# A change to a kernel

A Trainium2 kernel in Tile for eight cores. Each change is traced through the code before it is run; then its result is given, and at the end why.

## The inputs

From the reference program:

~~~python
kernel_name = 'mk_prb_d1_jaxref_r4_d2ff12'
_drawn_inputs = setup_float32
def setup_float32(seed: int=0):
    np.random.seed(seed)
    _w = jnp.asarray
    def _L0_attn_setup():
        import jax, jax.numpy as jnp
        import numpy as np
        B, S, E, H = (2, 512, 256, 16)
        D = E // H
        NEG_INF = -1e+30
        def alibi_slopes(n_head):
            return jnp.asarray([2.0 ** (-8.0 * (i + 1) / n_head) for i in range(n_head)], dtype=jnp.float32)
        key = jax.random.key(0)
        ks = jax.random.split(key, 5)
        scale = 0.02
        return {'x': jax.random.normal(ks[0], (B, S, E), dtype=jnp.float32), 'W_kqv': jax.random.normal(ks[1], (E, 3 * E), dtype=jnp.float32) * scale, 'b_kqv': jnp.zeros((3 * E,), dtype=jnp.float32), 'W_proj': jax.random.normal(ks[2], (E, E), dtype=jnp.float32) * scale, 'b_proj': jnp.zeros((E,), dtype=jnp.float32), 'slopes': alibi_slopes(H)}
    _L0_attn_in = _L0_attn_setup()
    def _L0_ffn_setup():
        import jax, jax.numpy as jnp
        import numpy as np
        key = jax.random.key(0)
        k0, k1, k2, k3 = jax.random.split(key, 4)
        B, S, D, F, E = (8, 512, 256, 512, 8)
        x = jax.random.normal(k0, (B, S, D), dtype=jnp.float32)
        Wg = jax.random.normal(k1, (D, E), dtype=jnp.float32) * 0.02
        W1 = jax.random.normal(k2, (E, D, F), dtype=jnp.float32) * 0.02
        W2 = jax.random.normal(k3, (E, F, D), dtype=jnp.float32) * 0.02
        return {'x': x, 'Wg': Wg, 'W1': W1, 'W2': W2}
    _L0_ffn_in = _L0_ffn_setup()
    _d = {'L0_attn_x': _L0_attn_in['x'], 'L0_attn_W_kqv': _L0_attn_in['W_kqv'], 'L0_attn_b_kqv': _L0_attn_in['b_kqv'], 'L0_attn_W_proj': _L0_attn_in['W_proj'], 'L0_attn_b_proj': _L0_attn_in['b_proj'], 'L0_attn_slopes': _L0_attn_in['slopes'], 'L0_ffn_Wg': _L0_ffn_in['Wg'], 'L0_ffn_W1': _L0_ffn_in['W1'], 'L0_ffn_W2': _L0_ffn_in['W2']}
    _x0 = _d['L0_attn_x']
    _d['L0_attn_x'] = jax.random.normal(jax.random.fold_in(jax.random.key(0), 1), (8, 512, 256), dtype=_x0.dtype)
    del _x0
    return _d
def setup_float32(seed=0):
    import zlib
    import numpy as np
    out = dict(_drawn_inputs(seed))
    spreads = {'L0_attn_b_kqv': (0.0, 0.278), 'L0_attn_b_proj': (0.0, 0.1)}
    factors = {'L0_ffn_Wg': 4.0, 'L0_ffn_W1': 3.803, 'L0_ffn_W2': 3.721, 'L0_attn_slopes': 2.909}
    for name, (base, spread) in spreads.items():
        noise = np.random.default_rng([zlib.crc32(name.encode()), seed]).standard_normal(out[name].shape)
        drawn = base * np.exp(spread * noise) if base else spread * noise
        out[name] = jnp.asarray(drawn.astype(out[name].dtype))
    for name, factor in factors.items():
        out[name] = (out[name] * factor).astype(out[name].dtype)
    return out
def setup_inputs():
    return {k: jnp.asarray(v).astype(jnp.bfloat16) for k, v in setup_float32(0).items()}
~~~

## The kernel

This version passes the check below.

~~~python
import numpy as np
import ml_dtypes
import concourse.bass as bass
import concourse.tile as tile
from concourse import mybir
from concourse.libnrt import PhysicalAddress
from concourse.replica_groups import get_dma_mask_from_physical, logical_to_physical_core_id
BF = mybir.dt.bfloat16
F16 = mybir.dt.float16
F32 = mybir.dt.float32
OP = mybir.AluOpType
ACT = mybir.ActivationFunctionType
AX = mybir.AxisListType
ENG = mybir.EngineType
GROUPS = [list(range(8))]
S, D, H, HD, E, F = 512, 256, 16, 16, 8, 512
TT = 4
NLIN = 4
CAP = 64
PIECES = [(0, 0, 128), (1, 0, 128), (2, 0, 64), (2, 64, 128), (3, 0, 64), (3, 64, 128)]
TWO_ONES = float(np.array([0x3F803F80], np.uint32).view(np.float32)[0])
def input_shard_spec():
    return {"L0_attn_x": (("core_a", "core_b", "hbm"), None, None)}
def _search_tables():
    lows = [0.0] + [2.0 ** e for e in (-110, -94, -78, -62, -46, -30, -14)] + [2.0 ** e for e in range(-8, 0)]
    lin = [lo >= 2.0 ** -8 for lo in lows]
    base = np.array(lows)
    sl = np.array([lo if l else 0.0 for lo, l in zip(lows, lin)])
    sg = np.array([0.0 if l else (lo or 2.0 ** -126) for lo, l in zip(lows, lin)])
    k = np.arange(128) % 16
    thr0 = base[k]
    f = base[None, :] + sl[None, :] * k[:, None] / 16 + sg[None, :] * (2.0 ** k[:, None] - 1)
    first = np.diff(f, axis=1, prepend=0.0)
    d = lambda v: np.tile(np.diff(v, prepend=0.0), (128, 1))
    kap = k[:, None] / 16.0
    j = np.arange(16)[None, :]
    tab_l = np.where(j == 0, kap / 16, 1 / 16.0)
    pw = np.where(j == 0, 1.0, 2.0 ** (j - 1.0))
    tab_g = np.where(j == 0, kap, pw * (1 + kap))
    w_l = np.where(j == 0, 1 / 16.0, 0.0) + 0 * kap
    w_g = pw + 0 * kap
    rows = np.stack([np.full((128, 16), 16.0 ** -(r + 1)) for r in range(NLIN)], axis=1).reshape(128, -1)
    cw = np.stack([16.0 ** -(r + 1) * (-k - 1 + k / 16.0) for r in range(NLIN)], axis=1)
    pad = np.stack([(np.arange(128) % 32 // 16) != g % 2 for g in range(4)], axis=1)
    return np.concatenate([thr0[:, None], first, d(base), d(sl), d(sg), tab_l, tab_g, w_l, w_g, rows, cw, pad, pad * 1e-20], axis=1)
def _consts():
    bf = ml_dtypes.bfloat16
    p = np.arange(128)
    ident = np.eye(128)
    upper = (p[:, None] < p[None, :]).astype(np.float32)
    i = np.arange(512)
    blk = (i % 128) * 14 // 128
    first = np.array([-(-128 * r // 14) for r in range(1, 14)])
    mk = np.zeros((128, 512))
    for h in range(4):
        mk[32 * h + 16] = (i // 256) * 256
        mk[32 * h + 17] = i % 256
        mk[32 * h + 18] = 1.0
        for r in range(13):
            mk[32 * h + 19 + r] = blk == r + 1
    cq = np.zeros((128, 512))
    for h in range(4):
        cq[32 * h:32 * h + 18] = 1.0
        cq[32 * h + 18] = -i
        for r in range(13):
            cq[32 * h + 19 + r] = np.where(i % 128 < first[r], -30000.0, 0.0)
    cb = np.concatenate([ident, upper, np.ones((128, 128)), mk, cq], axis=1).astype(bf)
    aug = np.zeros((1, 545), np.float32)
    aug[0, 0:512] = np.tile(np.arange(32) > 18, 16)
    aug[0, 512:544] = np.tile(np.arange(8) * 256.0, 4)
    aug[0, 544] = 1.0
    k = p % 16
    code = np.stack([256.0 * (2 * c + p // 64) + p % 64 for c in range(4)], axis=1)
    tie = np.tile(1.0 - np.arange(8) * 2.0 ** -22, (128, 4))
    cf = np.concatenate([ident, code, tie, _search_tables()], axis=1).astype(np.float32)
    oneh = np.concatenate([k[:, None] == np.arange(16)[None, :], (k == 0)[:, None] * 0 + 64.0], axis=1)
    s = np.arange(512)
    iota = np.tile(256.0 * (s // 64) + s % 64, (128, 1))
    ch = np.concatenate([iota, oneh], axis=1).astype(np.float16)
    return cb, aug.astype(bf), cf, ch
def kernel(tc: tile.TileContext, ins: dict, outs: list) -> None:
    nc = tc.nc
    x = ins["L0_attn_x"]
    wkqv, bkqv = ins["L0_attn_W_kqv"], ins["L0_attn_b_kqv"]
    wproj, bproj = ins["L0_attn_W_proj"], ins["L0_attn_b_proj"]
    slopes = ins["L0_attn_slopes"]
    wg, w1, w2 = ins["L0_ffn_Wg"], ins["L0_ffn_W1"], ins["L0_ffn_W2"]
    out = outs[0]
    V, A, G, T, SY = nc.vector, nc.scalar, nc.gpsimd, nc.tensor, nc.sync
    cb_np, aug_np, cf_np, ch_np = _consts()
    cb_d, aug_d, cf_d, ch_d = (nc.inline_tensor(a, n) for a, n in ((cb_np, "cbt"), (aug_np, "augt"), (cf_np, "cft"), (ch_np, "cht")))
    with (
        tc.sbuf_pool(name="c", bufs=1) as cp,
        tc.sbuf_pool(name="pt", bufs=10) as ptp,
        tc.sbuf_pool(name="hp", bufs=1) as hpool,
        tc.sbuf_pool(name="sm", bufs=2) as smp,
        tc.psum_pool(name="pa", bufs=2) as pa,
        tc.psum_pool(name="pv", bufs=1) as pv,
        tc.psum_pool(name="pm", bufs=1) as pm,
        tc.manual_schedule(),
    ):
        x_sb = cp.tile([128, TT, D], BF, name="x_sb")
        xr = x[0].rearrange("(t p) d -> p t d", p=128)
        SY.dma_start(out=x_sb[:, 0:2], in_=xr[:, 0:2])
        cb = cp.tile([128, 1408], BF, name="cb")
        A.dma_start(out=cb[:, 0:128], in_=cb_d[:, 0:128])
        SY.dma_start(out=x_sb[:, 2:4], in_=xr[:, 2:4])
        wg_sb = cp.tile([128, 2, E], BF, name="wg_sb")
        A.dma_start(out=wg_sb[:], in_=wg.rearrange("(k p) n -> p k n", p=128))
        wk_sb = cp.tile([128, 2, 768], BF, name="wk_sb")
        SY.dma_start(out=wk_sb[:, :, 0:512], in_=wkqv.rearrange("(k p) n -> p k n", p=128)[:, :, 0:512])
        A.preload_act_table_set("natural_log_exp_and_others")
        aug = cp.tile([1, 545], BF, name="aug")
        SY.dma_start(out=aug[:], in_=aug_d[:])
        augq = aug[:, 0:512].rearrange("p (h c) -> p h c", c=32)
        slp = cp.tile([1, H], BF, name="slp")
        SY.dma_start(out=slp[:], in_=slopes[:].unsqueeze(0))
        bq = cp.tile([1, H, HD], BF, name="bq")
        SY.dma_start(out=bq[:], in_=bkqv[256:512].rearrange("(a h c) -> a h c", a=1, c=16))
        SY.dma_start(out=cb[:, 128:1408], in_=cb_d[:, 128:1408])
        cf = cp.tile([128, cf_np.shape[1]], F32, name="cf")
        SY.dma_start(out=cf[:], in_=cf_d[:])
        SY.dma_start(out=wk_sb[:, :, 512:768], in_=wkqv.rearrange("(k p) n -> p k n", p=128)[:, :, 512:768])
        ch = cp.tile([128, 529], F16, name="ch")
        SY.dma_start(out=ch[:], in_=ch_d[:])
        bpr = cp.tile([1, D], BF, name="bpr")
        SY.dma_start(out=bpr[:], in_=bproj[:].unsqueeze(0))
        bvc = cp.tile([128, 2], BF, name="bvc")
        SY.dma_start(out=bvc[:], in_=bkqv[512:768].rearrange("(k p) -> p k", p=128))
        wp_sb = cp.tile([128, 2, D], BF, name="wp_sb")
        SY.dma_start(out=wp_sb[:], in_=wproj.rearrange("(k p) n -> p k n", p=128))
        w1_sb = cp.tile([128, E, 2, F], BF, name="w1_sb")
        w2_sb = cp.tile([128, E, 4, D], BF, name="w2_sb")
        ident, upper, ones = cb[:, 0:128], cb[:, 128:256], cb[:, 256:384]
        mk, cq = cb[:, 384:896], cb[:, 896:1408]
        identf, code = cf[:, 0:128], cf[:, 128:132]
        tie = cf[:, 132:164].rearrange("p (t e) -> p t e", e=E)
        o = 164
        thr0, t_first, t_base, t_sl, t_sg = cf[:, o:o + 1], cf[:, o + 1:o + 17], cf[:, o + 17:o + 33], cf[:, o + 33:o + 49], cf[:, o + 49:o + 65]
        tab_l, tab_g, tw_l, tw_g = (cf[:, o + 65 + 16 * n:o + 81 + 16 * n] for n in range(4))
        t_rows, t_cw = cf[:, o + 129:o + 129 + 16 * NLIN], cf[:, o + 129 + 16 * NLIN:o + 129 + 17 * NLIN]
        padm = cf[:, o + 129 + 17 * NLIN:o + 133 + 17 * NLIN]
        padt = cf[:, o + 133 + 17 * NLIN:o + 137 + 17 * NLIN]
        iota, oneh = ch[:, 0:512], ch[:, 512:529]
        wz = cp.tile([128, 512], BF, name="wz")
        V.memset(wz[:], 0.0)
        epst = cp.tile([128, 1], F32, name="epst")
        V.memset(epst[:], 1e-5)
        wpad = cp.tile([128, 2, 2, H, 32], BF, name="wpad")
        wpad32 = wpad[:].rearrange("p a b h c -> p (a b h c)").bitcast(F32)
        G.memset(wpad32, 0.0)
        every = [cp.tile([128, 7, D], BF, name=f"every{t}") for t in range(TT)]
        va = cp.tile([128, TT, H, 32], BF, name="va")
        G.memset(va[:].rearrange("p t h c -> p (t h c)").bitcast(F32), TWO_ONES)
        slc = slice(16, 19)
        warm = pv.tile([128, S], F32, name="warm", tag="y")
        for _ in range(6):
            T.matmul(warm[:], wz[:, 0:128], wz[:], start=True, stop=True)
        filler = lambda k: [T.matmul(warm[:], wz[:, 0:128], wz[:], start=True, stop=True) for _ in range(k)]
        xrT = cp.tile([128, 2, S], BF, name="xrT")
        xtp = pa.tile([128, 2, 1024], BF, name="xtp", tag="a")
        for t in range(TT):
            for kt in range(2):
                T.transpose(xtp[:, kt, t * 128:(t + 1) * 128], x_sb[:, t, kt * 128:(kt + 1) * 128], ident)
        st = cp.tile([128, TT, 6], F32, name="st")
        mv = cp.tile([128, TT, 2], F32, name="mv")
        for t in range(TT):
            V.bn_stats(st[:, t, :], x_sb[:, t, :])
        for t in range(TT):
            V.bn_aggr(mv[:, t, :], st[:, t, :])
        mean, var = mv[:, :, 0], mv[:, :, 1]
        rstd = cp.tile([128, TT], F32, name="rstd")
        lnv = cp.tile([128, TT], F32, name="lnv")
        nmr = cp.tile([128, TT], F32, name="nmr")
        A.activation(lnv[:], var, ACT.Ln, bias=epst[:])
        A.activation(rstd[:], lnv[:], ACT.Exp, scale=-0.5)
        V.tensor_copy(xrT[:, 0, :], xtp[:, 0, 0:512])
        filler(4)
        pr = cp.tile([128, TT, E], F32, name="pr")
        ms = cp.tile([128, TT, E], F32, name="ms")
        mx = cp.tile([128, TT], F32, name="mx")
        bc = lambda ap: ap.unsqueeze(2).to_broadcast([128, TT, E])
        xn = cp.tile([128, TT, D], BF, name="xn")
        V.scalar_tensor_tensor(out=nmr[:], in0=mean, scalar=-1.0, in1=rstd[:], op0=OP.mult, op1=OP.mult)
        G.tensor_scalar(out=xn[:, 3, :], in0=x_sb[:, 3, :], scalar1=rstd[:, 3:4], scalar2=nmr[:, 3:4], op0=OP.mult, op1=OP.add)
        for t in range(3):
            V.tensor_scalar(out=xn[:, t, :], in0=x_sb[:, t, :], scalar1=rstd[:, t:t + 1], scalar2=nmr[:, t:t + 1], op0=OP.mult, op1=OP.add)
        V.tensor_copy(xrT[:, 1, :], xtp[:, 1, 0:512])
        xnT = cp.tile([128, 2, S], BF, name="xnT")
        ntp = [pa.tile([128, 1024], BF, name="ntp0", tag="a"), pv.tile([128, 1024], BF, name="ntp1", tag="d")]
        lg = pm.tile([128, 5, E], F32, name="lg", tag="c")
        for t in range(TT):
            for kt in range(2):
                T.transpose(ntp[kt][:, t * 128:(t + 1) * 128], xn[:, t, kt * 128:(kt + 1) * 128], ident)
        for t in range(TT):
            for kt in range(2):
                T.matmul(lg[:, t, :], xrT[:, kt, t * 128:(t + 1) * 128], wg_sb[:, kt, :], start=(kt == 0), stop=(kt == 1))
        wsrc = lambda w, kt: wk_sb[:, kt, w * 256:(w + 1) * 256].rearrange("p (a b r c) -> p a r b c", a=2, b=4, r=2)
        wdst = lambda w, kt: wpad[:, kt, w, :, 0:16].rearrange("p (a r b) c -> p a r b c", a=2, r=2)
        G.tensor_scalar(out=wdst(1, 1), in0=wsrc(1, 1), scalar1=0.25, scalar2=None, op0=OP.mult)
        for t in range(TT):
            G.memset(every[t][:].rearrange("p r d -> p (r d)").bitcast(F32), 0.0)
        for kt in range(2):
            A.copy(wdst(0, kt), wsrc(0, kt))
        A.activation(wdst(1, 0), wsrc(1, 0), ACT.Copy, scale=0.25)
        A.copy(xnT[:, 0, :], ntp[0][:, 0:512])
        perm = lambda ap: ap.rearrange("p (a b r) c -> p a r b c", a=2, b=4)
        dperm = lambda ap: ap.rearrange("p (a r b) c -> p a r b c", a=2, r=2)
        V.tensor_copy(dperm(augq[:, :, slc]), perm(slp[:].unsqueeze(2).to_broadcast([1, H, 3])))
        V.tensor_scalar(out=dperm(augq[:, :, 0:16]), in0=perm(bq[:]), scalar1=0.25, scalar2=None, op0=OP.mult)
        V.tensor_copy(xnT[:, 1, :], ntp[1][:, 0:512])
        for kt in range(2):
            T.matmul(lg[:, 4, :], ones, wg_sb[:, kt, :], start=(kt == 0), stop=(kt == 1))
        scp = pm.tile([128, 4], F32, name="scp", tag="q")
        for g in range(4):
            T.matmul(scp[:, g:g + 1], aug[:, 128 * g:128 * g + 128], aug[:, 544:545], start=True, stop=True, skip_group_check=True)
        scal = cp.tile([128, 4], F32, name="scal")
        V.tensor_copy(scal[:], scp[:])
        V.tensor_tensor(out=ms[:], in0=bc(mean), in1=lg[:, 4, :].unsqueeze(1).to_broadcast([128, TT, E]), op=OP.mult)
        V.tensor_tensor(out=pr[:], in0=lg[:, 0:4, :], in1=ms[:], op=OP.subtract)
        V.tensor_tensor(out=pr[:], in0=pr[:], in1=bc(rstd[:]), op=OP.mult)
        prr = cp.tile([128, TT, E, 16], F32, name="prr")
        pT = pm.tile([128, S], F32, name="pT", tag="q")
        prT = cp.tile([128, S], F32, name="prT")
        qT = cp.tile([128, 4, S], BF, name="qT")
        kT = cp.tile([128, 4, S], BF, name="kT")
        def qkv_mm(g, w, ps, kts=(0, 1), add_mk=False):
            for kt in kts:
                T.matmul(ps, wpad[:, kt, w, 4 * g:4 * g + 4, :], xnT[:, kt, :], start=(kt == 0), stop=(kt == 1 and not add_mk))
            if add_mk:
                T.matmul(ps, ident, mk, start=False, stop=True)
        def qkv_ev(g, w, ps):
            if w:
                V.scalar_tensor_tensor(out=qT[:, g, :], in0=cq, scalar=scal[:, g:g + 1], in1=ps, op0=OP.mult, op1=OP.add)
            else:
                V.tensor_tensor(out=kT[:, g, :], in0=ps, in1=mk, op=OP.add)
        qps = {}
        def qkv(g, w, kt):
            if kt == 0:
                qps[g, w] = pm.tile([128, S], F32, name="psq", tag="q")
            qkv_mm(g, w, qps[g, w][:], (kt,))
            if kt == 1:
                qkv_ev(g, w, qps[g, w][:])
        vps = {}
        def v_mm(t):
            hf, i = t // 2, t % 2
            if not i:
                vps[hf] = pm.tile([128, 2, D], F32, name="psv", tag="c")
            for kt in range(2):
                T.matmul(vps[hf][:, i, :], xnT[:, kt, t * 128:(t + 1) * 128], wk_sb[:, kt, 512:768], start=(kt == 0), stop=(kt == 1))
        def v_ev(hf):
            for r in range(2):
                V.tensor_copy(va[:, 2 * hf:2 * hf + 2, r::2, 16 * r:16 * r + 16], vps[hf][:].rearrange("p t (h c) -> p t h c", c=16)[:, :, r::2, :])
        k0 = pa.tile([128, S], F32, name="k0", tag="a")
        q0 = pv.tile([128, S], F32, name="q0", tag="y")
        qkv_mm(0, 1, q0[:])
        qkv_mm(0, 0, k0[:], (0, 1), True)
        qkv_ev(0, 1, q0[:])
        V.tensor_reduce(mx[:], pr[:], AX.X, OP.max)
        V.tensor_tensor(out=pr[:], in0=pr[:], in1=bc(mx[:]), op=OP.subtract)
        A.copy(kT[:, 0, :], k0[:])
        A.activation(pr[:], pr[:], ACT.Exp)
        V.tensor_reduce(mx[:], pr[:], AX.X, OP.add)
        V.reciprocal(mx[:], mx[:])
        for t in range(TT):
            V.tensor_scalar(out=prr[:, t], in0=pr[:, t].unsqueeze(2).to_broadcast([128, E, 16]), scalar1=mx[:, t:t + 1], scalar2=None, op0=OP.mult)
        KIND = {"A": [(0, 0, 0, 512)], "B": [(3, 0, 384, 128), (1, 128, 128, 384)], "C": [(2, 0, 256, 256)]}
        pts = {}
        tiles = [(g, kind, hp) for g in range(4) for kind in "ABC" for hp in range(2)]
        yd = {}
        yTn = cp.tile([128, 2, S], BF, name="yTn")
        sps = {}
        FILL = (4, 5, 6, 7, 8, 9, 10, 11, 12, 13, 14, 15, 16, 17, 18, 19, 20, 21)
        def scores(n):
            g, kind, hp = tiles[n]
            ps = pa.tile([128, 2, S], F32, name="ps", tag="a")
            sps[n] = ps
            if n in FILL:
                T.matmul(ps[:, 0, :], wz[:, 0:128], wz[:], start=True, stop=True, skip_group_check=True)
            first = True
            for kt, c0, q0, w in KIND[kind]:
                for d0, d1, kk in ((0, 128, 32), (128, w, 19)):
                    if d1 <= d0:
                        continue
                    for j in range(2):
                        rg = 32 * (2 * hp + j)
                        T.matmul(ps[:, j, c0 + d0:c0 + d1], kT[rg:rg + kk, g, kt * 128:(kt + 1) * 128], qT[rg:rg + kk, g, q0 + d0:q0 + d1],
                                 start=first, stop=True, tile_position=(rg, 0), skip_group_check=True)
                    first = False
        def expo(n):
            g, kind, hp = tiles[n]
            w = 256 if kind == "C" else 512
            pt = ptp.tile([128, 2, S], BF, name="ptile")
            A.activation(pt[:, :, 0:w], sps.pop(n)[:, :, 0:w], ACT.Exp)
            nd = len(KIND[kind])
            dg = pt[:, :, 0:128 * nd].rearrange("p j (d c) -> p j d c", c=128)
            G.affine_select(out=dg, in_=dg, pattern=[[0, 2], [0, nd], [1, 128]], compare_op=OP.is_ge, fill=0.0, base=0, channel_multiplier=-1)
            pts[g, kind, hp] = pt
        k1 = pv.tile([128, S], F32, name="k1", tag="d")
        qkv_mm(1, 0, k1[:])
        v_mm(0)
        scores(0)
        scores(1)
        v_mm(1)
        for t in range(TT):
            T.transpose(pT[:, t * 128:(t + 1) * 128], prr[:, t].rearrange("p e r -> p (e r)"), identf)
        V.tensor_copy(prT[:], pT[:])
        vals = cp.tile([128, S], F32, name="vals")
        with tc.collective(replica_groups=GROUPS, shared_outs=[vals[:]], sems=1) as cc:
            (recv,) = cc.sems
            inc = cc.remote_dma_broadcast_einops(vals[:], prT[:], remote_sem=recv, rearrange="R (S a) c -> S (R a) c")
            cc.wait_inc(recv, inc or 16, acquire=[vals[:]])
        qkv_ev(1, 0, k1[:])
        v_ev(0)
        V.tensor_tensor(out=pr[:], in0=pr[:], in1=bc(mx[:]), op=OP.mult)
        xb = cp.tile([128, TT, D], F32, name="xb")
        pbs = cp.tile([128, D], F32, name="pbs")
        def bias_mm():
            pb = pm.tile([128, D], F32, name="pb", tag="c")
            for kt in range(2):
                T.matmul(pb[:], bvc[:, kt:kt + 1].to_broadcast([128, 128]), wp_sb[:, kt, :], start=(kt == 0), stop=False)
            T.matmul(pb[:], ones[0:1, :], bpr[:], start=False, stop=True)
            V.tensor_copy(pbs[:], pb[:])
        def av(g, kind):
            if g not in yd:
                yd[g] = pv.tile([128, S], F32, name="yy", tag="yd"[g % 2])
            for kt, c0, q0, w in KIND[kind]:
                for hl in range(4):
                    T.matmul(yd[g][32 * hl:32 * hl + 32, q0:q0 + w], va[:, kt, 8 * (g // 2) + 2 * hl + g % 2, :], pts[g, kind, hl // 2][:, hl % 2, c0:c0 + w],
                             start=(kind == "A"), stop=(kind == "C"), tile_position=(0, 32 * hl), skip_group_check=True)
        SHUF = [list(range(16, 32)) * 2, list(range(16)) * 2]
        nrm = {}
        yE = [cp.tile([128, S], BF, name=f"yE{g}") for g in range(4)]
        sums = cp.tile([128, 4], F32, name="sums")
        def norm1(g):
            nrm[g] = smp.tile([128, S], F32, name="dn")
            V.stream_shuffle(nrm[g][:], yd[g][:], SHUF[g % 2])
        def norm2(g, on_act=True):
            dn = nrm[g][:]
            if on_act:
                A.activation(dn, dn, ACT.Ln)
                A.activation(dn, dn, ACT.Exp, scale=-1.0)
            else:
                V.reciprocal(dn, dn)
        def norm3(g):
            V.scalar_tensor_tensor(out=yE[g][:], in0=yd[g][:], scalar=padt[:, g:g + 1], in1=nrm[g][:], op0=OP.add, op1=OP.mult, accum_out=sums[:, g:g + 1])
        def pair(p):
            V.tensor_tensor(out=yTn[:, p, :], in0=yE[2 * p][:], in1=yE[2 * p + 1][:], op=OP.mult)
        good = cp.tile([128, 4], BF, name="good")
        gtm = cp.tile([128, 4], F32, name="gtm")
        fls = cp.tile([1, 2], F32, name="fls")
        flag = cp.tile([1, 1], mybir.dt.int32, name="flag")
        def checks1():
            V.scalar_tensor_tensor(out=gtm[:], in0=sums[:], scalar=511.5, in1=padm, op0=OP.is_ge, op1=OP.mult)
            V.scalar_tensor_tensor(out=good[:], in0=sums[:], scalar=512.5, in1=gtm[:], op0=OP.is_le, op1=OP.mult)
        def checks2():
            ps = pa.tile([1, 20], F32, name="flp", tag="a")
            T.matmul(ps[:, 0:4], ones[:, 0:1], good[:], start=True, stop=True, skip_group_check=True)
            for i in range(2):
                T.matmul(ps[:, 4:20].rearrange("p (h e) -> p h e", e=E), ones[:, 0:1], ohb[:, i:4:2, :], start=(i == 0), stop=(i == 1), skip_group_check=True)
            V.tensor_reduce(fls[:, 0:1], ps[:, 0:4], AX.X, OP.add)
            V.tensor_reduce(fls[:, 1:2], ps[:, 4:20], AX.X, OP.max)
            V.tensor_scalar(out=fls[:, 0:1], in0=fls[:, 0:1], scalar1=255.5, scalar2=None, op0=OP.is_lt)
            V.scalar_tensor_tensor(out=flag[:], in0=fls[:, 1:2], scalar=CAP + 0.5, in1=fls[:, 0:1], op0=OP.is_ge, op1=OP.max)
        junk = cp.tile([128, S], BF, name="junk")
        jk = cp.tile([128, 17], F32, name="jk")
        thr = [thr0] + [cp.tile([128, 1], F32, name=f"thr{r}")[:] for r in range(1, 2 + NLIN + 1)]
        rowb = cp.tile([128, 17], F32, name="rowb")
        sls = cp.tile([128, 2], F32, name="sls")
        wrow = cp.tile([128, 16], F32, name="wrow")
        gtmp = cp.tile([128, 16], F32, name="gtmp")
        w2c = cp.tile([128, 1], F32, name="w2c")
        rows = cp.tile([128, NLIN, 17], F32, name="rows")
        cw = cp.tile([128, NLIN], F32, name="cw")
        def count(r):
            acc = smp.tile([128, 1], F16, name="acc")
            V.tensor_scalar(out=junk[:], in0=vals[:], scalar1=thr[r], scalar2=None, op0=OP.is_ge, op1=OP.add, accum_out=acc[:])
            return acc
        def cmm(acc):
            cn = pm.tile([128, 17], F32, name="cn", tag="c")
            T.matmul(cn[:], acc[:].to_broadcast([128, 128]), oneh, start=True, stop=True)
            return cn
        def weigh(cn, row, dst):
            n = row.shape[-1]
            V.scalar_tensor_tensor(out=jk[:, 0:n], in0=cn[:, 0:n], scalar=512.0, in1=row, op0=OP.is_ge, op1=OP.mult, accum_out=dst)
        def after(r, cn):
            if r == 0:
                weigh(cn, t_first, thr[1])
                acc = count(1)
                weigh(cn, t_sl, sls[:, 0:1])
                weigh(cn, t_sg, sls[:, 1:2])
                weigh(cn, t_base, rowb[:, 16:17])
                for tl, tg, dst in ((tab_l, tab_g, rowb[:, 0:16]), (tw_l, tw_g, wrow[:])):
                    V.tensor_scalar(out=dst, in0=tl, scalar1=sls[:, 0:1], scalar2=None, op0=OP.mult)
                for tl, tg, dst in ((tab_l, tab_g, rowb[:, 0:16]), (tw_l, tw_g, wrow[:])):
                    V.scalar_tensor_tensor(out=dst, in0=tg, scalar=sls[:, 1:2], in1=dst, op0=OP.mult, op1=OP.add)
                return acc
            if r == 1:
                weigh(cn, rowb[:], thr[2])
                acc = count(2)
                weigh(cn, wrow[:], w2c[:])
                V.tensor_scalar(out=rows[:, :, 0:16], in0=t_rows.rearrange("p (r k) -> p r k", k=16), scalar1=w2c[:], scalar2=None, op0=OP.mult)
                V.tensor_scalar(out=cw[:], in0=t_cw, scalar1=w2c[:], scalar2=None, op0=OP.mult)
                V.tensor_tensor(out=rows[:, 0, 16:17], in0=thr[2], in1=cw[:, 0:1], op=OP.add)
                return acc
            weigh(cn, rows[:, r - 2, :], thr[r + 1])
            if r == NLIN + 1:
                return None
            acc = count(r + 1)
            V.tensor_tensor(out=rows[:, r - 1, 16:17], in0=thr[r + 1], in1=cw[:, r - 1:r], op=OP.add)
            return acc
        thrs = cp.tile([128, E, 1], F32, name="thrs")
        prq = cp.tile([128, TT, E], F32, name="prq")
        gate = cp.tile([128, TT], F32, name="gate")
        slot = cp.tile([128, TT], F16, name="slot")
        gp = cp.tile([128, TT, E], F32, name="gp")
        ghl = cp.tile([128, TT, 2], BF, name="ghl")
        gsl = cp.tile([128, 4, 2], F32, name="gsl")
        ohb = cp.tile([128, TT, E], BF, name="ohb")
        P = cp.tile([128, TT, S], BF, name="P")
        Gm = cp.tile([128, 4, S], BF, name="Gm")
        sTh = cp.tile([128, S], F16, name="sTh")
        def exchange_thr():
            with tc.collective(replica_groups=GROUPS, shared_outs=[thrs[:]], sems=1) as cc:
                (recv,) = cc.sems
                inc = cc.remote_dma_broadcast_einops(thrs[:], thr[NLIN + 2].unsqueeze(2) if len(thr[NLIN + 2].shape) == 3 else thr[NLIN + 2],
                                                     remote_sem=recv, repeat="R p f -> S p R f")
                cc.wait_inc(recv, inc or 16, acquire=[thrs[:]])
        sc = cp.tile([128, TT, E], F32, name="sc")
        tmp = cp.tile([128, TT, E], F32, name="tmp")
        slf = cp.tile([128, TT], F32, name="slf")
        def route1():
            V.tensor_tensor(out=sc[:], in0=pr[:], in1=thrs[:, :, 0].unsqueeze(1).to_broadcast([128, TT, E]), op=OP.is_ge)
            V.scalar_tensor_tensor(out=sc[:], in0=sc[:], scalar=float(2.0 ** -60), in1=prq[:], op0=OP.max, op1=OP.mult)
            V.tensor_reduce(mx[:], sc[:], AX.X, OP.max)
            V.tensor_tensor(out=ohb[:], in0=sc[:], in1=bc(mx[:]), op=OP.is_equal)
        def gates():
            G.tensor_tensor(out=gp[:], in0=ohb[:], in1=pr[:], op=OP.mult)
            G.tensor_tensor(out=gp[:, :, 0:4], in0=gp[:, :, 0:4], in1=gp[:, :, 4:8], op=OP.add)
            G.tensor_tensor(out=gp[:, :, 0:2], in0=gp[:, :, 0:2], in1=gp[:, :, 2:4], op=OP.add)
            G.tensor_tensor(out=gate[:], in0=gp[:, :, 0], in1=gp[:, :, 1], op=OP.add)
            G.tensor_copy(ghl[:, :, 0], gate[:])
            G.tensor_tensor(out=ghl[:, :, 1], in0=gate[:], in1=ghl[:, :, 0], op=OP.subtract)
        def slot_gates():
            ps = pm.tile([128, 4, 2, 2], F32, name="gsp", tag="c")
            for c in range(4):
                for hf in range(2):
                    for i in range(2):
                        t = 2 * hf + i
                        T.matmul(ps[:, c, hf, :], P[:, t, c * 128:(c + 1) * 128], ghl[:, t, :], start=(i == 0), stop=(i == 1), skip_group_check=True)
            V.tensor_reduce(gsl[:], ps[:], AX.X, OP.add)
        def route2():
            ps = pm.tile([128, TT, E], F32, name="pos", tag="c")
            T.matmul(ps[:], upper, ohb[:], start=True, stop=True, skip_group_check=True)
            T.matmul(ps[:], ones[0:1, :], aug[:, 512:544], start=False, stop=True, skip_group_check=True)
            T.matmul(ps[:, 1:4:2, :], ones, ohb[:, 0:4:2, :], start=False, stop=True, skip_group_check=True)
            V.tensor_tensor(out=tmp[:], in0=ohb[:], in1=ps[:], op=OP.mult)
            V.tensor_reduce(slf[:], tmp[:], AX.X, OP.add)
            V.tensor_copy(slot[:], slf[:])
            for t in range(TT):
                V.tensor_scalar(out=P[:, t, :], in0=iota, scalar1=slf[:, t:t + 1], scalar2=None, op0=OP.is_equal)
        def route3():
            sT = pm.tile([128, S], F32, name="sT", tag="c")
            for t in range(TT):
                T.matmul(sT[:, t * 128:(t + 1) * 128], slot[:, t:t + 1].to_broadcast([128, 128]), ident, start=True, stop=True, skip_group_check=True)
            V.tensor_copy(sTh[:], sT[:])
        xsT = cp.tile([128, 2, E, 2, 64], BF, name="xsT")
        def gather(hf, kt):
            ps = pm.tile([128, S], F32, name="px", tag="q" if kt else "c")
            for i in range(2):
                t = 2 * hf + i
                T.matmul(ps[:], xn[:, t, kt * 128:(kt + 1) * 128], P[:, t, :], start=(i == 0), stop=(i == 1))
            (A.copy if hf and kt else V.tensor_copy)(xsT[:, kt, :, hf, :], ps[:].rearrange("p (e r) -> p e r", r=64))
        sched = {
            0: [lambda: qkv(1, 1, 0), lambda: qkv(1, 1, 1)],
            1: [lambda: v_mm(2), lambda: v_mm(3), lambda: v_ev(1)],
            2: [lambda: qkv(2, 0, 0), lambda: qkv(2, 0, 1)],
            3: [0],
            4: [lambda: av(0, "A")],
            5: [lambda: qkv(2, 1, 0), 0],
            6: [lambda: av(0, "B")],
            7: [lambda: qkv(2, 1, 1), 0],
            8: [lambda: av(0, "C"), lambda: qkv(3, 0, 0)],
            9: [lambda: norm1(0), 0],
            10: [lambda: av(1, "A"), bias_mm],
            11: [lambda: qkv(3, 0, 1), 0],
            12: [lambda: av(1, "B"), lambda: qkv(3, 1, 0)],
            13: [lambda: qkv(3, 1, 1), 0],
            14: [lambda: av(1, "C")],
            15: [lambda: norm1(1), route1],
            16: [lambda: av(2, "A")],
            17: [route2, gates],
            18: [lambda: av(2, "B"), lambda: gather(0, 0)],
            20: [route3, lambda: av(2, "C"), lambda: norm1(2), lambda: gather(0, 1), lambda: pair(0)],
            21: [lambda: av(3, "A")],
            22: [lambda: av(3, "B"), lambda: gather(1, 0)],
            23: [lambda: norm2(2), lambda: gather(1, 1), lambda: norm3(2), lambda: av(3, "C"), lambda: norm1(3)],
        }
        rnd, acc = 0, None
        NT = len(tiles)
        for n in range(NT):
            expo(n)
            if n + 2 < NT:
                scores(n + 2)
            if n == 1:
                acc = count(0)
                V.tensor_copy(w1_sb[0:1, 0, 0, 0:1], acc[0:1, :])
                for e in range(E):
                    SY.dma_start(out=w1_sb[:, e], in_=w1[e].rearrange("(k p) f -> p k f", p=128))
                    SY.dma_start(out=w2_sb[:, e], in_=w2[e].rearrange("(k p) f -> p k f", p=128))
            for f in sched.get(n, ()):
                if f:
                    f()
                    continue
                acc = after(rnd, cmm(acc))
                rnd += 1
                if acc is None:
                    exchange_thr()
            if n in (12, 18):
                norm2(n // 6 - 2)
            if n in (13, 19):
                norm3(n // 6 - 2)
            if n == NT - 1:
                for c in range(4):
                    G.tensor_scalar(out=Gm[:, c, :], in0=sTh[:], scalar1=code[:, c:c + 1], scalar2=None, op0=OP.is_equal)
                for t in range(TT):
                    G.tensor_tensor(out=xb[:, t], in0=x_sb[:, t], in1=pbs[:], op=OP.add)
            if n == 10:
                G.tensor_tensor(out=prq[:], in0=pr[:], in1=tie, op=OP.mult)
        hs = cp.tile([128, E, 4, 128], BF, name="hs")
        ysb = cp.tile([128, 4, 2, D], BF, name="ysb")
        res = cp.tile([128, TT, D], BF, name="res")
        def up(e2):
            ps = pa.tile([128, 2, 4, 128], F32, name="psh", tag="a")
            for kt in range(2):
                for j in range(2):
                    e = 2 * e2 + j
                    for ft in range(4):
                        T.matmul(ps[:, j, ft, :], w1_sb[:, e, kt, ft * 128:(ft + 1) * 128], xsT[:, kt, e].rearrange("p a b -> p (a b)"),
                                 start=(kt == 0 and ft == 0), stop=(kt == 1), skip_group_check=True)
            A.activation(hs[:, 2 * e2:2 * e2 + 2], ps[:], ACT.Gelu)
        def down(hf, e2):
            py = pa.tile([128, D], F32, name="py", tag="a") if e2 == 2 or hf and e2 > 1 else pm.tile([128, D], F32, name="py", tag="q" if e2 % 2 else "c")
            for ft in range(4):
                for j in range(2):
                    e = 2 * e2 + j
                    T.matmul(py[64 * j:64 * j + 64, :], hs[:, e, ft, hf * 64:hf * 64 + 64], w2_sb[:, e, ft, :],
                             start=(ft == 0), stop=(ft == 3), tile_position=(0, 64 * j), skip_group_check=True)
            if hf:
                V.tensor_scalar(out=ysb[:, e2, hf, :], in0=py[:], scalar1=gsl[:, e2, hf:hf + 1], scalar2=None, op0=OP.mult)
            else:
                A.activation(ysb[:, e2, hf, :], py[:], ACT.Copy, scale=gsl[:, e2, hf:hf + 1])
        pcs = {}
        def spread(hf):
            for t in (2 * hf, 2 * hf + 1):
                for c in range(4):
                    T.matmul(pcs[t][:], Gm[:, c, t * 128:(t + 1) * 128], ysb[:, c, hf, :], start=False, stop=(c == 3), skip_group_check=True)
                if hf:
                    finish(t)
        def proj(hf):
            for t in (2 * hf, 2 * hf + 1):
                if t not in pcs:
                    pcs[t] = pv.tile([128, D], F32, name="pc", tag="yd"[t % 2])
                for p in range(2):
                    T.matmul(pcs[t][:], yTn[:, p, t * 128:(t + 1) * 128], wp_sb[:, p, :], start=(p == 0), stop=False, skip_group_check=True)
        def finish(t):
            V.tensor_tensor(out=res[:, t, :], in0=pcs[t][:], in1=xb[:, t, :], op=OP.add)
        fsc = cp.tile([128, 2, S], F32, name="fsc")
        fp = cp.tile([128, 2, S], BF, name="fp")
        fpT = cp.tile([128, 2, TT, 128], BF, name="fpT")
        fmx = cp.tile([128, 2], F32, name="fmx")
        fmk = cp.tile([128, 896], F32, name="fmk")
        hd = cp.tile([128, TT, S], BF, name="hd")
        fq = cp.tile([128, 128], BF, name="fq")
        fk = cp.tile([128, S], BF, name="fk")
        fv = cp.tile([128, TT, 224], BF, name="fv")
        fy = cp.tile([128, 2, S], F32, name="fy")
        fyf = fy[:].rearrange("p r s -> p (r s)")
        pos = cp.tile([128, TT, E], F32, name="pos")
        def attention_with_max():
            A.preload_act_table_set("natural_log_exp_and_others")
            G.memset(fmk[:], 0.0)
            G.affine_select(out=fmk[:], in_=fmk[:], pattern=[[-1, 896]], compare_op=OP.is_ge, fill=-1e30, base=384, channel_multiplier=1)
            qTf = qT[:].rearrange("p g s -> p (g s)")
            kTf = kT[:].rearrange("p g s -> p (g s)")
            vaf = va[:].rearrange("p t h c -> p t (h c)")
            yTf = yTn[:].rearrange("p a s -> p (a s)")
            with tc.For_i(0, 2) as p:
                with tc.For_i(0, 2) as r:
                    G.tensor_copy(fk[:], kTf[:, bass.ds(p * 1024 + r * 512, 512)])
                    G.tensor_copy(fv[:], vaf[:, :, bass.ds(p * 256 + r * 32, 224)])
                    with tc.For_i(0, TT) as qt:
                        py = pm.tile([128, 128], F32, name="pyf", tag="q")
                        V.tensor_copy(fq[:], qTf[:, bass.ds(p * 1024 + r * 512 + qt * 128, 128)])
                        for hp in range(2):
                            ps = pa.tile([128, 2, S], F32, name="psf", tag="a")
                            for j in range(2):
                                rg = 32 * (2 * hp + j)
                                T.matmul(ps[:, j, :], fq[rg:rg + 19, :], fk[rg:rg + 19, :], start=True, stop=True,
                                         tile_position=(rg, 0), skip_group_check=True)
                            V.tensor_tensor(out=fsc[:], in0=ps[:], in1=fmk[:, bass.ds(384 - qt * 128, 512)].unsqueeze(1).to_broadcast([128, 2, S]), op=OP.add)
                            V.tensor_reduce(fmx[:], fsc[:], AX.X, OP.max)
                            V.tensor_tensor(out=fsc[:], in0=fsc[:], in1=fmx[:].unsqueeze(2).to_broadcast([128, 2, S]), op=OP.subtract)
                            A.activation(fp[:], fsc[:], ACT.Exp)
                            pt = pa.tile([128, 2, TT, 128], BF, name="ptf", tag="a")
                            for j in range(2):
                                for kt in range(TT):
                                    T.transpose(pt[:, j, kt, :], fp[:, j, kt * 128:(kt + 1) * 128], ident)
                            V.tensor_copy(fpT[:], pt[:])
                            for j in range(2):
                                hl = 2 * hp + j
                                for kt in range(TT):
                                    T.matmul(py[32 * hl:32 * hl + 32, :], fv[:, kt, 64 * hl:64 * hl + 32], fpT[:, j, kt, :],
                                             start=(kt == 0), stop=(kt == TT - 1), tile_position=(0, 32 * hl), skip_group_check=True)
                        V.tensor_copy(fyf[:, bass.ds(r * 512 + qt * 128, 128)], py[:])
                for r in range(2):
                    V.stream_shuffle(fsc[:, r, :], fy[:, r, :], SHUF[r])
                    V.reciprocal(fsc[:, r, :], fsc[:, r, :])
                    V.tensor_tensor(out=fp[:, r, :], in0=fy[:, r, :], in1=fsc[:, r, :], op=OP.mult)
                V.tensor_tensor(out=yTf[:, bass.ds(p * 512, 512)], in0=fp[:, 0, :], in1=fp[:, 1, :], op=OP.mult)
        def overflow_tokens():
            ps = pm.tile([128, TT, E], F32, name="posf", tag="c")
            T.matmul(ps[:], upper, ohb[:], start=True, stop=True, skip_group_check=True)
            T.matmul(ps[:, 1:4:2, :], ones, ohb[:, 0:4:2, :], start=False, stop=True, skip_group_check=True)
            V.scalar_tensor_tensor(out=pos[:], in0=ps[:], scalar=float(CAP), in1=ohb[:], op0=OP.is_ge, op1=OP.mult)
            V.tensor_tensor(out=pos[:], in0=pos[:], in1=bc(gate[:]), op=OP.mult)
            w1f, w2f = w1_sb[:].rearrange("p e k f -> p (e k f)"), w2_sb[:].rearrange("p e k d -> p (e k d)")
            posf = pos[:].rearrange("p t e -> p (t e)")
            with tc.For_i(0, E) as e:
                for ft in range(4):
                    ph = pm.tile([128, S], F32, name="phf", tag="q")
                    for kt in range(2):
                        T.matmul(ph[:], w1f[:, bass.ds(e * 1024 + kt * 512 + ft * 128, 128)], xnT[:, kt, :], start=(kt == 0), stop=(kt == 1))
                    A.activation(hd[:, ft, :], ph[:], ACT.Gelu)
                for t in range(TT):
                    po = pm.tile([128, D], F32, name="pof", tag="c")
                    for ft in range(4):
                        T.matmul(po[:], hd[:, ft, t * 128:(t + 1) * 128], w2f[:, bass.ds(e * 1024 + ft * 256, 256)], start=(ft == 0), stop=(ft == 3))
                    V.scalar_tensor_tensor(out=xb[:, t, :], in0=po[:], scalar=posf[:, bass.ds(e + t * E, 1)], in1=xb[:, t, :], op0=OP.mult, op1=OP.add)
        outr = out.rearrange("r (t p) d -> p r t d", p=128)
        with tc.collective(replica_groups=GROUPS, shared_outs=[e[:] for e in every], sems=len(PIECES)) as cc:
            slot_gates()
            up(0)
            norm2(3, on_act=False)
            up(1)
            up(2)
            norm3(3)
            checks1()
            pair(1)
            up(3)
            down(0, 0)
            down(0, 1)
            checks2()
            down(0, 2)
            down(0, 3)
            proj(0)
            flv = nc.values_load(flag[:], min_val=0, max_val=1)
            with tc.If(flv > 0):
                attention_with_max()
                overflow_tokens()
                proj(0)
            spread(0)
            finish(0)
            finish(1)
            for e2 in range(4):
                down(1, e2)
            proj(1)
            spread(1)
            for arm in tc.SwitchCoreId([ENG.Pool, ENG.SP]):
                r = arm.logical % 8
                peer = lambda k: PhysicalAddress.from_phys(logical_to_physical_core_id(arm.logical - r + k, arm.pa.node_id), arm.pa.node_id)
                if r:
                    dst = peer(0)
                    mask = get_dma_mask_from_physical(arm.pa.phys, dst.phys)
                    for k, (t, p0, p1) in enumerate(PIECES):
                        cc.remote_dma(every[t][p0:p1, r - 1, :], res[p0:p1, t, :], remote_sem=cc.sems[k], pid=dst.pnc, routing_id=dst.rid, dma_engine_mask=mask)
                else:
                    cc.wait_entry_barrier(synchronizes=[every[0][:]])
                    tot = sum(bin(get_dma_mask_from_physical(peer(k).phys, arm.pa.phys)).count("1") for k in range(1, 8))
                    for k, (t, p0, p1) in enumerate(PIECES):
                        cc.wait_inc(cc.sems[k], tot, acquire=[every[t][p0:p1]])
                        SY.dma_start(out=outr[p0:p1, 1:8, t, :], in_=every[t][p0:p1])
        for t in range(2):
            A.dma_start(out=outr[:, 0, t, :], in_=res[:, t, :])
        G.dma_start(out=outr[:, 0, 2:4, :], in_=res[:, 2:4, :])
~~~

## The check

Each version is built for the chip and then run in the instruction-level simulator with its race detector on. The run must end, and the outputs must be finite and agree with the reference within bounds. A version can fail by a data race, a semaphore race, a deadlock, NaN or inf, wrong values, a read of memory that it has not written, or a refusal by the build. The simulator fills memory that was never written with NaN and refuses most reads of bytes that still belong to an earlier tile. Tile gives a tile its slot at its first write; tiles of one tag take their slots in the order in which the code first writes them, while other ready work may be reordered; a deadlock over slots is found when the kernel is built.

## Change 1, to the kernel above

~~~diff
--- before.py
+++ after.py
@@ -270,7 +270,7 @@
         yd = {}
         yTn = cp.tile([128, 2, S], BF, name="yTn")
         sps = {}
-        FILL = (4, 5, 6, 7, 8, 9, 10, 11, 12, 13, 14, 15, 16, 17, 18, 19, 20, 21)
+        FILL = (4, 5, 6, 7, 8, 9, 10, 11, 12, 13, 14, 15, 16, 17, 18, 19)
         def scores(n):
             g, kind, hp = tiles[n]
             ps = pa.tile([128, 2, S], F32, name="ps", tag="a")
@@ -460,7 +460,7 @@
             for t in range(TT):
                 V.tensor_scalar(out=P[:, t, :], in0=iota, scalar1=slf[:, t:t + 1], scalar2=None, op0=OP.is_equal)
         def route3():
-            sT = pm.tile([128, S], F32, name="sT", tag="c")
+            sT = pm.tile([128, S], F32, name="sT", tag="q")
             for t in range(TT):
                 T.matmul(sT[:, t * 128:(t + 1) * 128], slot[:, t:t + 1].to_broadcast([128, 128]), ident, start=True, stop=True, skip_group_check=True)
             V.tensor_copy(sTh[:], sT[:])
@@ -470,31 +470,41 @@
             for i in range(2):
                 t = 2 * hf + i
                 T.matmul(ps[:], xn[:, t, kt * 128:(kt + 1) * 128], P[:, t, :], start=(i == 0), stop=(i == 1))
-            (A.copy if hf and kt else V.tensor_copy)(xsT[:, kt, :, hf, :], ps[:].rearrange("p (e r) -> p e r", r=64))
+            V.tensor_copy(xsT[:, kt, :, hf, :], ps[:].rearrange("p (e r) -> p e r", r=64))
+        hs = cp.tile([128, E, 4, 128], BF, name="hs")
+        ups = []
+        def up1(e):
+            ps = pm.tile([128, 4, 128], F32, name="ph1", tag="q" if e else "c")
+            for kt in range(2):
+                for ft in range(4):
+                    T.matmul(ps[:, ft, :], w1_sb[:, e, kt, ft * 128:(ft + 1) * 128], xsT[:, kt, e].rearrange("p a b -> p (a b)"),
+                             start=(kt == 0 and ft == 0), stop=(kt == 1), skip_group_check=True)
+            ups.append(ps)
         sched = {
             0: [lambda: qkv(1, 1, 0), lambda: qkv(1, 1, 1)],
             1: [lambda: v_mm(2), lambda: v_mm(3), lambda: v_ev(1)],
             2: [lambda: qkv(2, 0, 0), lambda: qkv(2, 0, 1)],
             3: [0],
-            4: [lambda: av(0, "A")],
-            5: [lambda: qkv(2, 1, 0), 0],
-            6: [lambda: av(0, "B")],
-            7: [lambda: qkv(2, 1, 1), 0],
-            8: [lambda: av(0, "C"), lambda: qkv(3, 0, 0)],
-            9: [lambda: norm1(0), 0],
-            10: [lambda: av(1, "A"), bias_mm],
-            11: [lambda: qkv(3, 0, 1), 0],
-            12: [lambda: av(1, "B"), lambda: qkv(3, 1, 0)],
-            13: [lambda: qkv(3, 1, 1), 0],
-            14: [lambda: av(1, "C")],
-            15: [lambda: norm1(1), route1],
-            16: [lambda: av(2, "A")],
-            17: [route2, gates],
-            18: [lambda: av(2, "B"), lambda: gather(0, 0)],
-            20: [route3, lambda: av(2, "C"), lambda: norm1(2), lambda: gather(0, 1), lambda: pair(0)],
-            21: [lambda: av(3, "A")],
-            22: [lambda: av(3, "B"), lambda: gather(1, 0)],
-            23: [lambda: norm2(2), lambda: gather(1, 1), lambda: norm3(2), lambda: av(3, "C"), lambda: norm1(3)],
+            4: [lambda: av(0, "A"), 0],
+            5: [lambda: qkv(2, 1, 0)],
+            6: [0, lambda: av(0, "B")],
+            7: [0, lambda: qkv(2, 1, 1)],
+            8: [lambda: av(0, "C")],
+            9: [0, lambda: norm1(0)],
+            10: [lambda: av(1, "A"), 0],
+            11: [bias_mm, lambda: qkv(3, 0, 0)],
+            12: [lambda: av(1, "B"), lambda: qkv(3, 0, 1)],
+            13: [lambda: qkv(3, 1, 0), route1],
+            14: [lambda: av(1, "C"), lambda: qkv(3, 1, 1)],
+            15: [route2, gates, lambda: norm1(1)],
+            16: [lambda: av(2, "A"), lambda: gather(0, 0)],
+            17: [lambda: gather(0, 1)],
+            18: [lambda: av(2, "B"), lambda: gather(1, 0)],
+            19: [lambda: gather(1, 1)],
+            20: [slot_gates, lambda: av(2, "C"), lambda: norm1(2), route3],
+            21: [lambda: av(3, "A"), lambda: up1(0)],
+            22: [lambda: av(3, "B"), lambda: up1(1), lambda: pair(0)],
+            23: [lambda: norm2(2), lambda: av(3, "C"), lambda: norm1(3)],
         }
         rnd, acc = 0, None
         NT = len(tiles)
@@ -525,9 +535,8 @@
                     G.tensor_scalar(out=Gm[:, c, :], in0=sTh[:], scalar1=code[:, c:c + 1], scalar2=None, op0=OP.is_equal)
                 for t in range(TT):
                     G.tensor_tensor(out=xb[:, t], in0=x_sb[:, t], in1=pbs[:], op=OP.add)
-            if n == 10:
+            if n == 6:
                 G.tensor_tensor(out=prq[:], in0=pr[:], in1=tie, op=OP.mult)
-        hs = cp.tile([128, E, 4, 128], BF, name="hs")
         ysb = cp.tile([128, 4, 2, D], BF, name="ysb")
         res = cp.tile([128, TT, D], BF, name="res")
         def up(e2):
@@ -639,16 +648,17 @@
                     V.scalar_tensor_tensor(out=xb[:, t, :], in0=po[:], scalar=posf[:, bass.ds(e + t * E, 1)], in1=xb[:, t, :], op0=OP.mult, op1=OP.add)
         outr = out.rearrange("r (t p) d -> p r t d", p=128)
         with tc.collective(replica_groups=GROUPS, shared_outs=[e[:] for e in every], sems=len(PIECES)) as cc:
-            slot_gates()
-            up(0)
+            for e in range(2):
+                A.activation(hs[:, e], ups[e][:], ACT.Gelu)
             norm2(3, on_act=False)
             up(1)
             up(2)
             norm3(3)
+            norm3(2)
             checks1()
             pair(1)
+            down(0, 0)
             up(3)
-            down(0, 0)
             down(0, 1)
             checks2()
             down(0, 2)
~~~

### Trace

**Step 1. The hunks in order.**
- `FILL` loses 20 and 21: two zero matmuls fewer into the `ps` tiles of tag "a".
- `route3`: `sT` moves from PSUM tag "c" to "q".
- `gather`: all four evacuations now run on V.
- `hs` is declared earlier. New are `ups` and `up1(e)`, one-bank tiles of tag "c" (e=0) and "q" (e=1).
- `sched`: search rounds, the `qkv(3, ...)` calls, `bias_mm`, routing, gathers, `slot_gates` and `pair(0)` move, and `up1` comes in; `norm3(2)` leaves entry 23.
- `prq` is formed at n=6 instead of n=10.
- Tail: `slot_gates()` and `up(0)` go, two Gelu activations over `ups` come, `norm3(2)` follows `norm3(3)`, and `down(0, 0)` precedes `up(3)`.

**Step 2. FILL.** Without the filler, does `scores(20)` or `scores(21)` start its banks cleanly? Tiles 20 and 21 are kind "B". The first entry (3, 0, 384, 128) has d0=0, d1=128, and issues j=0 and j=1 with `start=first` true, one per bank. Those clear both banks' bits, and later pieces write other columns with the bits clear, so they overwrite. The filler supplied no data. Tile 22 never had one.

**Step 3. Search rounds.** `after` returns None at r = NLIN+1 = 5, so six zeros are needed. The new table holds them at n = 3, 4, 6, 7, 9, 10: six, with r=5 at n=10. `thr` has entries 0 to 6, and `exchange_thr` sends `thr[NLIN + 2]`, which is `thr[6]`, written by `weigh(cn, rows[:, r - 2, :], thr[r + 1])` at r=5. At n=4 r=1 reads `rowb` and `wrow`, both written on V in round 0. `acc` has two slots, each read by one `cmm`. First round, middle round (r=3 uses `rows[:, 1]`, whose column 16 is written at r=2) and last round agree.

**Step 4. `prq` and `route1`.** `route1` at n=13 reads `prq`, `pr` and `thrs`. `prq` is written on G after the n=6 entries from `pr`, which was normalised by the `bc(mx)` multiply on V before the loop; its operand `tie` is in `cf`. `route1` overwrites `mx` only after that multiply, also on V. `thrs` arrives under `cc.wait_inc(recv, inc or 16, acquire=[thrs[:]])`, traced at n=10. Could V blocking in `route1` stop a peer? A core's send needs its own `thr[6]` and the earlier `vals` exchange, both with their V work ahead of `route1`. From these no cross-core cycle follows.

**Step 5. QKV deadlines.** g=2 tiles begin at 12, and `scores(12)` is issued at n=10; `qkv(2,1,1)` is at n=7, `qkv(2,0,1)` at n=2. g=3 begins at 18, with `scores(18)` at n=16; `qkv(3,0,1)` is at 12 and `qkv(3,1,1)` at 14. Does anything of tag "q" come between the two halves of a split projection? Between 5 and 7 only `cn` (tag "c"); between 11 and 12 nothing; between 13 and 14 only `route1`, which uses no PSUM. Each half-filled bank survives.

**Step 6. Tags "c" and "q" over time.** Tag "c": `cn` through n=10, `pb` at 11, `pos` at 15, `px` at 16 and 18, `gsp` at 20, `ph1` for e=0 at 21, then `py` in `down(0, 0)`. Tag "q": `psq` through 14, `px` at 17 and 19, `sT` at 20, `ph1` for e=1 at 22, then `py` in `down(0, 1)`. Each predecessor's last reader is on V, or A for the `ph1` tiles, and is written in the code before its successor's first write. Held across the loop's end are the two `ph1` tiles. Does anything ask for "c" or "q" between n=22 and the Gelus? Entry 23 is `norm2(2)`, `av(3,"C")` and `norm1(3)`: tag "d" and SBUF only. `up(1)` and `up(2)` use tag "a". The slots free at `A.activation(hs[:, e], ups[e][:], ACT.Gelu)`, which depends on the T matmuls of `up1` and on what stands ahead of it on A, all written earlier in the code. No slot cycle.

**Step 7. `up1` contents.** The tile is 4×128 fp32, exactly one bank. `start` holds only at kt=0, ft=0: it clears the bank, ft=1..3 find clear bits and overwrite, and kt=1 accumulates, which is the bit rule the Trainium skill gives under "PSUM — Partial Sum Buffer". It reads `xsT[:, kt, e]`, both halves. The four gathers are at 16, 17, 18 and 19, before n=21, and each writes its `[:, kt, :, hf, :]`. `w1_sb[:, 0]` and `[:, 1]` come from the DMAs traced at n=1. The Gelus write `hs[:, 0]` and `hs[:, 1]`, exactly what `up(0)` supplied; `up(1..3)` supply 2 to 7.

**Step 8. Routing order.** `route2` (15) reads `ohb` from `route1` (13) and writes `P`, `slf`, `slot`. `gates` (15) writes `ghl` on G. `gather(0,0)` at 16 reads `P` and `xn`. `slot_gates` at 20 reads `P` and `ghl` and writes all of `gsl`, whose first reader is `down(0, 0)` in the tail. `route3` at 20 reads `slot`; `sTh` is written on V before the `Gm` loop at n=23. V reads PSUM and writes bf16 to SBUF in `gather`, which is legal for it.

**Step 9. Normalisation.** Does moving `norm3(2)` block a slot? `yd[2]` holds "y" from n=16, after `norm3(0)` at 13; the next "y" user is `pcs[0]` in `proj(0)`, written after `norm3(2)`. `yd[3]` takes "d" at 21, after `norm3(1)` at 19. `dn` has two slots: `nrm[2]` at 20 needs `norm3(0)`, `nrm[3]` at 23 needs `norm3(1)`; both are earlier. Now `nrm[2]` and `nrm[3]` live together, which is two, so they fit. `norm2(2)` on A precedes `norm3(2)`. `checks1` reads all four columns of `sums` after `norm3(2)`, and `pair(1)` reads `yE[2]`, `yE[3]` afterwards. `pair(0)` at 22 has `yE[0]` and `yE[1]` from 13 and 19.

**Step 10. Tail order.** T runs `up(1)`, `up(2)`, `down(0,0)`, `up(3)`. `up(3)` needs the "a" slot of `up(1)`, freed by its Gelu, which stands ahead of the `down(0,0)` Copy on A. That Copy needs only `hs[:, 0:2]`, `w2_sb` and `gsl`. The chain runs forward. Copy after Gelu needs no other table set by the skill's "ScalarE: Activation LUTs" (copy is filler in every set). `hs` keeps its shape, so SBUF does not grow.

**Step 11. Weighing.** The riskiest new accesses are the `ph1` tiles held in "c" and "q" across the loop's end. They close at `A.activation(hs[:, e], ups[e][:], ACT.Gelu)`, ahead of `down(0, 0)` and `down(0, 1)`. All moved reads have earlier writers and the arithmetic is unchanged. The forecast is a pass; the remaining doubt is an ordering of the collectives that the printed lines do not show.

Verdict before the run: it passes the check (chance of passing: 90 in 100).

### Result

The version passed the check.

## Why change 1 passed

A near version read memory that it had not written, or went out of bounds:

~~~text
concourse.bass_interp.WorkerFailure: Worker process crashed during simulation: 1 (exit code 1), 2 (exit code 1), 3 (exit code 1), 4 (exit code 1), 5 (exit code 1), 6 (exit code 1), 7 (exit code 1), 8 (exit code 1)
Worker 1 raised RuntimeError: Attempt to read data for sbuf tensor sums_313 (id: 52) accessed memory that's partially uninitialized
(The other workers' errors are in this exception's `raised`, and on stderr.)
~~~

From that version to this one:

~~~diff
--- before.py
+++ after.py
@@ -271,5 +271,5 @@
         yTn = cp.tile([128, 2, S], BF, name="yTn")
         sps = {}
-        FILL = (4, 5, 6, 7, 8, 9, 10, 11, 12, 13, 14, 15, 16, 17)
+        FILL = (4, 5, 6, 7, 8, 9, 10, 11, 12, 13, 14, 15, 16, 17, 18, 19)
         def scores(n):
             g, kind, hp = tiles[n]
@@ -484,12 +484,13 @@
             0: [lambda: qkv(1, 1, 0), lambda: qkv(1, 1, 1)],
             1: [lambda: v_mm(2), lambda: v_mm(3), lambda: v_ev(1)],
-            2: [0, lambda: qkv(2, 0, 0), lambda: qkv(2, 0, 1)],
-            4: [0, lambda: av(0, "A")],
+            2: [lambda: qkv(2, 0, 0), lambda: qkv(2, 0, 1)],
+            3: [0],
+            4: [lambda: av(0, "A"), 0],
             5: [lambda: qkv(2, 1, 0)],
             6: [0, lambda: av(0, "B")],
-            7: [lambda: qkv(2, 1, 1), 0],
+            7: [0, lambda: qkv(2, 1, 1)],
             8: [lambda: av(0, "C")],
             9: [0, lambda: norm1(0)],
-            10: [0, lambda: av(1, "A")],
+            10: [lambda: av(1, "A"), 0],
             11: [bias_mm, lambda: qkv(3, 0, 0)],
             12: [lambda: av(1, "B"), lambda: qkv(3, 0, 1)],
@@ -654,6 +655,6 @@
             up(2)
             norm3(3)
+            norm3(2)
             checks1()
-            norm3(2)
             pair(1)
             down(0, 0)
~~~

The place nearest to breaking is the moved `norm3(2)`. Its `accum_out=sums[:, g:g + 1]` is the only write of column 2 of `sums`, and `checks1` reads the whole tile in `V.scalar_tensor_tensor(out=gtm[:], in0=sums[:], ...)`, then again for `good`. The kernel before the change wrote that column inside the loop, in entry 23. The changed one takes it out of `sched` and keeps it right with `norm3(2)` between `norm3(3)` and `checks1()`; columns 0 and 1 come from the loop at n=13 and n=19.

The near version had `checks1()` ahead of `norm3(2)`. Columns 0, 1 and 3 were written and column 2 was not, which fits the message: a read of `sums_313` that is "partially uninitialized". The message names the tile, not the reading instruction; `checks1` is the only reader of `sums` in the printed code, so the read is its own. The rule comes from the message and the check: a read of unwritten bytes such as this one on V stops the run. All these instructions stand on V in the order of the code, so the late write could not serve the earlier read.

The other differing lines, `FILL` and the round placement, touch no bytes of `sums`; neither was run alone.

On a chip. No chip run of this version is shown, and a pass in the simulator leaves that open.

The trace in hindsight. The forecast was right. Step 9 decided it: "`checks1` reads all four columns of `sums` after `norm3(2)`" is the condition the near version breaks. Step 11 ranked the `ph1` slots as riskier, though the fault met next door was in `sums`.

Step 5 is false in its lists: "only `cn`", "between 11 and 12 nothing", "only `route1`". `av(0, "B")`, `av(1, "B")` and `av(1, "C")` also stand between those halves, on PSUM tags "y" and "d", as do `scores` tiles on tag "a" and, after entry 13, `norm3(0)`, which reads tag "y". None takes tag "q", so the half-filled banks still survive.

The other counts recheck: six rounds, one bank per `ph1`, two `dn` slots. The doubt over unseen collective ordering is settled for the simulator only.

To carry over. When a call that fills one column through `accum_out` moves out of a loop into a tail, check that every column is written before the first read of the whole tile.
